# A change to a kernel

A Trainium2 kernel in raw Bass. Each change is traced through the code before it is run; then its result is given, and at the end why.

## The inputs

From the reference program:

~~~python
kernel_name = 'mk_prb_d1_jaxref_r4_e43d69'
_drawn_inputs = setup_inputs
def setup_inputs(seed: int=0):
    np.random.seed(seed)
    _w = jnp.asarray
    def _L0_attn_setup():
        import jax, jax.numpy as jnp
        import numpy as np
        import math
        D_MODEL = 256
        NUM_HEADS = 16
        D_HEAD = D_MODEL // NUM_HEADS
        N_FREQ = D_HEAD // 2 + 1
        COMPRESSION_RATIO = 0.5
        def _spectral_filter(t, mask):
            tf = jnp.fft.rfft(t, axis=-1)
            tf = tf * mask
            return jnp.fft.irfft(tf, n=t.shape[-1], axis=-1).astype(t.dtype)
        key = jax.random.key(seed)
        k_x, k_qkv, k_out, k_b, k_m = jax.random.split(key, 5)
        B, S = (2, 512)
        x = jax.random.normal(k_x, (B, S, D_MODEL), dtype=jnp.float32)
        w_qkv = jax.random.normal(k_qkv, (D_MODEL, 3 * D_MODEL), dtype=jnp.float32) / math.sqrt(D_MODEL)
        w_out = jax.random.normal(k_out, (D_MODEL, D_MODEL), dtype=jnp.float32) / math.sqrt(D_MODEL)
        b_out = jax.random.normal(k_b, (D_MODEL,), dtype=jnp.float32) * 0.01
        init_logit = math.log(COMPRESSION_RATIO / (1.0 - COMPRESSION_RATIO))
        mask_logits = init_logit + 0.1 * jax.random.normal(k_m, (N_FREQ,), dtype=jnp.float32)
        return {'x': x, 'w_qkv': w_qkv, 'w_out': w_out, 'b_out': b_out, 'mask_logits': mask_logits}
    _L0_attn_in = _L0_attn_setup()
    def _L0_ffn_setup():
        import jax, jax.numpy as jnp
        import numpy as np
        import math
        BETA = 0.9
        THRESHOLD = 1.0
        NUM_STEPS = 5
        ALPHA = 2.0
        @jax.custom_vjp
        def spike_fn(u):
            return (u > 0).astype(u.dtype)
        def _spike_fwd(u):
            return (spike_fn(u), u)
        def _spike_bwd(u, g):
            s = jnp.pi / 2.0 * ALPHA * u
            return (g * (ALPHA / 2.0) / (1.0 + s * s),)
        spike_fn.defvjp(_spike_fwd, _spike_bwd)
        key = jax.random.key(seed)
        k1, k2, k3 = jax.random.split(key, 3)
        n_embd = 256
        x = jax.random.normal(k1, (4, 512, n_embd), dtype=jnp.float32)
        W_fc = jax.random.normal(k2, (4 * n_embd, n_embd), dtype=jnp.float32) / math.sqrt(n_embd)
        W_proj = jax.random.normal(k3, (n_embd, 4 * n_embd), dtype=jnp.float32) / math.sqrt(4 * n_embd)
        return {'x': x, 'W_fc': W_fc, 'W_proj': W_proj}
    _L0_ffn_in = _L0_ffn_setup()
    _d = {'L0_attn_x': _L0_attn_in['x'], 'L0_attn_w_qkv': _L0_attn_in['w_qkv'], 'L0_attn_w_out': _L0_attn_in['w_out'], 'L0_attn_b_out': _L0_attn_in['b_out'], 'L0_attn_mask_logits': _L0_attn_in['mask_logits'], 'L0_ffn_W_fc': _L0_ffn_in['W_fc'], 'L0_ffn_W_proj': _L0_ffn_in['W_proj']}
    _x0 = _d['L0_attn_x']
    _d['L0_attn_x'] = jax.random.normal(jax.random.fold_in(jax.random.key(seed), 1), (2, 2048, 256), dtype=_x0.dtype)
    del _x0
    return _d
def setup_inputs(seed=0):
    import zlib
    import numpy as np
    out = dict(_drawn_inputs(seed))
    spreads = {}
    factors = {'L0_attn_b_out': 7.009, 'L0_attn_mask_logits': 35.705}
    for name, (base, spread) in spreads.items():
        noise = np.random.default_rng([zlib.crc32(name.encode()), seed]).standard_normal(out[name].shape)
        drawn = base * np.exp(spread * noise) if base else spread * noise
        out[name] = jnp.asarray(drawn.astype(out[name].dtype))
    for name, factor in factors.items():
        out[name] = (out[name] * factor).astype(out[name].dtype)
    return out
~~~

## The kernel

This version passes the check below. Parts that the changes do not touch are left out, as marked.

~~~python
from contextlib import ExitStack
import numpy as np
import concourse.bass as bass
from concourse import mybir
P = 128
B, S, D = 2, 2048, 256
H, DH = 16, 16
F = 4 * D
NF = DH // 2 + 1
TOK = B * S
KC = D // P
NT = TOK // P
TB = S // P
BLK = 512
NB = TOK // BLK
KT = BLK // P
QB = 2 * H * DH // P
FC = F // P
HALF = S // 2
ROWS = 4 * DH + 2
UNITS = 2 * TB
STEPS = 2 * TB
LEAD = 8
FIRST_MAX = 2 * (UNITS - LEAD)
ALONE = STEPS * (B * H - 1) + LEAD
LAG = 2
# ... lines 27 to 33 stand in the diff
SPIKES = 5
BETA = 0.9
EPS = 1e-5
SCALE = float(DH) ** -0.5
# ... lines 38 to 43 left out
def build(nc, x, wqk, wv, wout, bout, logits, wfc, wproj, basis, eye, out):
    with ExitStack() as ctx:
        def sb(name, shape, dt=F32):
            return ctx.enter_context(nc.sbuf_tensor(name, shape, dt))
        def sem(name):
            return ctx.enter_context(nc.semaphore(name))
        qk_dram = nc.dram_tensor("qk_scratch", [2, H, 2, DH, TOK], F32, kind="Internal").ap()
# ... lines 51 to 53 left out
        attnT = sb("attnT", [P, KC, TOK])
        counts = sb("counts", [P, NT, D], BF16)
        qst = [sb(f"qst{i}", [ROWS, S], F32R) for i in range(2)]
        kst = [sb(f"kst{i}", [ROWS, S], F32R) for i in range(2)]
        qup = sb("qup", [P, S], F32R)
        kup = [sb(f"kup{i}", [P, HALF], F32R) for i in range(2)]
        probs = sb("probs", [P, PS, HALF])
        vst = [sb(f"vst{i}", [P, TB, 32]) for i in range(2)]
        wfc_sb = sb("wfc_sb", [P, KC, F])
        wproj_sb = sb("wproj_sb", [P, FC, D])
        wout_sb = sb("wout_sb", [P, KC, D])
        bout_sb = sb("bout_sb", [P, D])
        ident = sb("ident", [P, P])
        relu_sb = sb("relu_sb", [P, FC, P])
        hid_sb = sb("hid_sb", [P, FC, P])
        y_sb = sb("y_sb", [P, D])
        lif = sb("lif", [P, 7, D])
        o_sb = sb("o_sb", [P, 2, TB // 2, 32])
        o_scaled = sb("o_scaled", [P, TB // 2, 32])
        o_turned = [sb(f"o_turned{i}", [P, D]) for i in range(2)]
        pmax = sb("pmax", [P, TB, 4])
# ... lines 75 to 77 left out
        rden = sb("rden", [P, TB // 2])
        stats = sb("stats", [P, KT, 6])
        meanvar = sb("meanvar", [P, KT, 2])
        rstd = sb("rstd", [P, 5, KT])
        carrier = sb("carrier", [P, 2])
        filt = sb("filt", [P, 3, NF])
# ... lines 84 to 92 stand in the diff
        wqk_raw = early[:, at:at + QB * D].rearrange("p (b d) -> p b d", b=QB)
        at += QB * D
        wqk_sb = early[:, at:at + KC * QB * P].rearrange("p (c e) -> p c e", c=KC)
        at += KC * QB * P
# ... lines 97 to 99 left out
        assert at + 2 * P <= NT * D // 2
        filter_acc = [filter_sb, early[:, at + P:at + 2 * P]]
        ends = [xnT[:, t // 4, (t % 4) * KT * D:(t % 4 + 1) * KT * D].rearrange("p (k d) -> p k d", k=KT) for t in range(NB)]
        ring = ctx.enter_context(nc.psum_tensor("ring", [P, 3, HALF], F32))
# ... lines 104 to 109 stand in the diff
            return ring[:, (4 * (g // 2) + g % 2) % 3, :]
        def unit_slot(g):
            return ring[:, (4 * (g // 2) + 2 + g % 2) % 3, :]
        mx = max_slot.rearrange("p (c e) -> p c e", c=2)
        proj_end = [ring[:, k, :].rearrange("p (k d) -> p k d", k=KT) for k in range(3)]
# ... lines 115 to 120 stand in the diff
        filt_act = sem("filt_act")
        filt_dve = sem("filt_dve")
        fold_done = sem("fold_done")
        fold_taken = sem("fold_taken")
        x_landed = [sem(f"x_landed{i}") for i in range(2)]
        ln_step = sem("ln_step")
        var_ready = sem("var_ready")
        std_ready = sem("std_ready")
        ln_done = sem("ln_done")
        tr_done = sem("tr_done")
        xb_ready = sem("xb_ready")
        xnt_copied = sem("xnt_copied")
# ... lines 133 to 141 stand in the diff
        kup_in = [sem(f"kup_in{i}") for i in range(2)]
        mx_ready = sem("mx_ready")
        mx_taken = sem("mx_taken")
        max_step = sem("max_step")
# ... lines 146 to 163 left out
        out_moved = [[sem(f"out_moved{b}_{half}") for half in range(2)] for b in range(B)]
        end_x = [sem(f"end_x{i}") for i in range(NB)]
# ... lines 166 to 170 left out
        x_blocks = x.rearrange("b (n k p) d -> (b n) p k d", k=KT, p=P)
        out_blocks = out.rearrange("b (n k p) d -> (b n) p k d", k=KT, p=P)
        def use(i, k):
            return USES * i + 2 + k
        DOWN, UP_A, UP_B = range(USES)
        def qk_psum(w):
            return banks[:, w % QK_BANKS, :]
# ... lines 178 to 192 stand in the diff
                    sp.dma_start(zero_dram[r:r + 1, c * HALF:(c + 1) * HALF],
                                 probs[0:1, 3, :]).then_inc(zero_out, 16)
            def store_block(t):
                for w in range(QB):
# ... lines 197 to 204 stand in the diff
                    for dup in range(2):
                        r = (2 * part + dup) * DH
                        sp.dma_start(qst[b][r:r + DH, :].bitcast(F32), qk_dram[0, h, part, :, tok]).then_inc(stack_in[b], 16)
                for dup in range(2):
                    r = dup * 2 * DH
                    src = qk_dram[1, h, :, :, tok].rearrange("r d t -> (r d) t")
                    sp.dma_start(kst[b][r:r + 2 * DH, :].bitcast(F32), src).then_inc(stack_in[b], 16)
            def load_upper_keys(h, b):
                for dup in range(2):
                    r = SIDE + dup * 2 * DH
                    src = qk_dram[1, h, :, :, b * S:(b + 1) * S].rearrange("r d (u c e) -> (r d) u c e", u=2, c=2)
                    sp.dma_start(kup[b][r:r + 2 * DH, :].rearrange("p (u e) -> p u e", u=2).bitcast(F32),
                                 src[:, :, 1, :]).then_inc(kup_in[b], 16)
            def load_upper_queries(h, b, half):
                cols = slice(half * HALF, (half + 1) * HALF)
                for part in range(2):
                    for dup in range(2):
                        r = SIDE + (2 * part + dup) * DH
                        src = qk_dram[0, h, part, :, b * S + half * HALF:b * S + (half + 1) * HALF]
                        sp.dma_start(qup[r:r + DH, cols].bitcast(F32), src).then_inc(qup_in[half], 16)
            def store_shift(n, b, half):
                sp.wait_ge(shift_turned, n + 1)
                cols = slice(half * HALF, (half + 1) * HALF)
                dst = qst[b][4 * DH:ROWS, cols].rearrange("r (t j q) -> r t j q", j=4, q=32)
                for j in range(4):
                    sp.dma_start(dst[:, :, j, :].bitcast(F32), shiftT[32 * j:32 * j + 16, :]).then_inc(shift_in, 16)
            def move_output(i, half):
                n, h, b = 2 * i + half, i // 2, i % 2
                sp.wait_ge(out_turned, n + 1)
                row, col = h * DH % P, b * S + half * HALF
                dst = attnT[row:row + DH, h * DH // P, col:col + HALF].rearrange("e (t j q) -> e t j q", j=4, q=32)
# ... lines 236 to 270 stand in the diff
                    sp.wait_ge(exp_done, STEPS * i + 2)
                    load_stack(h + b, 1 - b)
                    load_upper_keys(h + b, 1 - b)
                    load_upper_queries(h + b, 1 - b, 0)
                if i:
                    move_output(i - 1, 1)
                store_shift(2 * i + 1, b, 1)
                if not last:
                    sp.wait_ge(mx_ready, FIRST_MAX + STEPS * i + LEAD)
                    load_upper_queries(h + b, 1 - b, 1)
                else:
                    sp.wait_ge(misc_full, use(i - 1, UP_B) + 1)
                    for t in range(NB):
                        sp.dma_start(ends[t], x_blocks[t]).then_inc(end_x[t], 16)
                move_output(i, 0)
                if not last:
                    store_shift(2 * i + 2, 1 - b, 0)
# ... lines 288 to 293 left out
            for t in range(NB):
                sp.wait_ge(end_sum, t + 1)
                sp.dma_start(out_blocks[t], ends[t]).then_inc(end_out, 16)
            sp.wait_ge(end_out, 16 * NB)
        @block.gpsimd
        def _(pool):
            pool.memset(probs[0:1, 3, :], 0.0).then_inc(preset, 1)
            pool.wait_ge(preset, 1)
            pool.memset(lif[:, 4, :], 0.0).then_inc(preset, 1)
            for i in range(2):
                pool.wait_ge(preset, 2 + 3 * i)
                pool.memset(kst[i][4 * DH:ROWS, :].bitcast(F32), 1.0).then_inc(preset, 1)
                pool.wait_ge(preset, 3 + 3 * i)
                pool.memset(vst[i][:, :, DH:DH + 1], 1.0).then_inc(preset, 1)
                pool.wait_ge(preset, 4 + 3 * i)
                pool.memset(vst[i][:, :, DH + 1:32], 0.0).then_inc(preset, 1)
            pool.sem_inc(tr_done, 2)
            pool.sem_inc(xnt_copied, 2)
            pool.sem_inc(lo_done, QK_BANKS)
# ... lines 313 to 320 stand in the diff
            with pool.Fori(0, NB // 2) as n:
                for p in range(2):
                    t = 2 * n + p
                    pool.wait_ge(xb_ready, t + 1)
                    pool.tensor_copy(xnT[:, :, bass.ds(t * BLK, BLK)], xb[:, p]).then_inc(xnt_copied, 1)
            def stage_v(h, b, after):
                pool.wait_ge(pv_done, after)
                pool.tensor_copy(vst[b][:, :, 0:DH],
                                 v_all[:, b * TB:(b + 1) * TB, bass.ds(h * DH, DH)]).then_inc(vst_ready, 1)
            pool.wait_ge(v_taken, NB + 1)
# ... lines 331 to 333 left out
            def square(tile, part, k):
                c = slice(part * FC // 2, (part + 1) * FC // 2)
                pool.wait_ge(misc_taken, use(tile - 1, k) + 1)
                pool.tensor_tensor(hid_sb[:, c], relu_sb[:, c], relu_sb[:, c], ALU.mult).then_inc(squared, 1)
            square(0, 0, UP_A)
            def head(h, b, last=False):
# ... lines 340 to 348 left out
                for step in range(1, SPIKES):
# ... lines 350 to 352 left out
                    pool.tensor_tensor(mem, upd, spks[(step + 1) % 2], ALU.subtract).then_inc(lif_step, 1)
# ... lines 354 to 362 left out
                pool.tensor_copy(counts[:, bass.ds(i, 1), :].rearrange("p a d -> p (a d)"), acc).then_inc(lif_done, 1)
# ... lines 364 to 371 left out
        def _(act):
            act.wait_ge(logits_in, 16)
            act.activation(filt[:, 1, :], filt[:, 0, :], ACT.Exp, scale=-1.0).then_inc(filt_act, 1)
            def deviation(t):
                act.wait_ge(var_ready, t + 1)
                act.activation(rstd[:, 1, :], rstd[:, 0, :], ACT.Sqrt).then_inc(std_ready, 1)
            def take_transposed(t, p):
                act.wait_ge(tr_done, t + 1 + 2)
# ... lines 380 to 390 stand in the diff
                               ACT.Copy).then_inc(v_taken, 1)
            deviation(0)
            take_transposed(0, 0)
            act.wait_ge(fold_done, 1)
# ... lines 395 to 413 stand in the diff
                act.wait_ge(pv_done, g + 1)
                act.activation(probs[:, s % PS, :], score_slot(g), ACT.Exp, scale=SCALE).then_inc(exp_done, 1)
            def take_up(tile, part, k):
                act.wait_ge(misc_full, use(tile - 1, k) + 1)
                act.wait_ge(squared, 2 * tile + part + 1)
                act.activation(relu_sb[:, part * FC // 2:(part + 1) * FC // 2, :],
                               misc.rearrange("p (f t) -> p f t", f=FC // 2), ACT.Relu).then_inc(misc_taken, 1)
            def head(h, b, last=False):
                i = 2 * h + b
                for s in range(FIRST, STEPS + FIRST):
                    if s == 10:
                        take_up(i, 1, UP_B)
                    if s == 26:
                        act.wait_ge(misc_full, use(i, DOWN) + 1)
                        act.wait_ge(lif_done, i + 1)
                        act.activation(y_sb[:], misc[:, 0:D], ACT.Copy).then_inc(misc_taken, 1)
                    if s == 34 and not last:
                        take_up(i + 1, 0, UP_A)
# ... lines 432 to 441 stand in the diff
                for b in range(B):
                    head(h, b)
            head(H - 1, 0)
            head(H - 1, 1, last=True)
        @block.tensor
        def _(pe):
            def transpose_block(t, p):
                pe.wait_ge(ln_done, t + 1)
                for c in range(KC):
                    for k in range(KT):
                        mm = pe.transpose(even_slot[:, c * BLK + k * P:c * BLK + (k + 1) * P],
                                          x_norm[:, p, k, c * P:(c + 1) * P], ident[:])
                mm.then_inc(tr_done, 1)
            def fold_filter():
                pe.wait_ge(const_in, 48)
                pe.wait_ge(filt_dve, NF + 2)
                for w in range(QB):
                    for c in range(KC):
                        mm = pe.matmul(odd_slot[:, c * BLK + w * P:c * BLK + (w + 1) * P],
                                       wqk_raw[:, w, c * P:(c + 1) * P], filter_acc[(NF - 1) % 2],
# ... lines 462 to 469 stand in the diff
                pe.wait_ge(xb_ready, t + 1)
                for w in range(QB):
                    pe.wait_ge(lo_done, QB * t + w + 1)
                    for c in range(KC):
                        mm = pe.matmul(qk_psum(w), wqk_sb[:, c, w * P:(w + 1) * P], xb[:, p, c, :],
                                       start=(c == 0), stop=(c == KC - 1))
                        if c == KC - 1:
                            mm.then_inc(qk_ready, 1)
                        if n is not None:
                            first_max(n + 2 * w + c)
            def project_v(t, p, n=None):
                pe.wait_ge(v_taken, t + 1)
                for k in range(KT):
                    for c in range(KC):
                        mm = pe.matmul(odd_slot[:, k * D:(k + 1) * D], xb[:, p, c, k * P:(k + 1) * P], wv_sb[:, c, :],
                                       start=(c == 0), stop=(c == KC - 1))
                        if k == KT - 1 and c == KC - 1:
                            mm.then_inc(v_ready, 1)
                        if n is not None:
                            first_max(n + 2 * k + c)
            def next_transpose(t, p):
                pe.wait_ge(xb_ready, t)
                transpose_block(t, p)
            pe.wait_ge(ident_in, 16)
# ... lines 494 to 517 stand in the diff
                pe.matmul(slot[:, 0:BLK], qst[b][0:SIDE, toks], kst[b][0:SIDE, 2 * part * BLK:(2 * part + 1) * BLK],
                          start=True, stop=True)
                pe.matmul(slot[:, BLK:2 * BLK], qup[SIDE:2 * SIDE, toks], kup[b][SIDE:2 * SIDE, part * BLK:(part + 1) * BLK],
                          start=True, stop=True).then_inc(mx_ready, 1)
            def scores(g, s, b):
                half, kt = s // TB, s % TB
                for c in range(2):
                    q = half * HALF + c * BLK
                    mm = pe.matmul(score_slot(g)[:, c * BLK:(c + 1) * BLK], kst[b][:, kt * P:(kt + 1) * P],
                                   qst[b][:, q:q + BLK], start=True, stop=True)
                mm.then_inc(score_ready, 1)
            def times_v(g, s, b):
                half, kt = s // TB, s % TB
                quarters = probs[:, s % PS, :].rearrange("p (t j q) -> p j t q", j=4, q=32)
                pe.wait_ge(exp_done, g + 1 + 2)
                for j in range(4):
                    mm = pe.matmul(po[32 * j:32 * (j + 1), half * D:(half + 1) * D], vst[b][:, kt, :],
                                   quarters[:, j], start=(kt == 0), stop=(kt == TB - 1))
# ... lines 536 to 538 left out
            def pair(h, b, s, last=False, beside=lambda: None):
                i = 2 * h + b
                g = STEPS * i + s
                ahead = s < LEAD or not last
                mb = b if s < LEAD else 1 - b
# ... lines 544 to 550 stand in the diff
                    pe.wait_ge(qup_in[1], 64 * (i + 2))
                if scored:
                    if s % STEPS == 0:
                        pe.wait_ge(shift_in, 64 * (2 * i + (3 if s else 1)))
                    if s == TB:
# ... lines 556 to 563 left out
                        elif x:
                            pe.wait_ge(exp_done, x + 2)
                        scores(x, x % STEPS, sb_)
# ... lines 567 to 572 stand in the diff
                        pe.wait_ge(mx_taken, taken(g - 1))
                    maxima(g, (s - LEAD) % UNITS, mb)
                if ahead:
                    pe.wait_ge(exp_done, g + 3)
                    maxima(g + 1, (s + 1 - LEAD) % UNITS, mb)
                for v in (s - LAG, s - LAG + 1):
                    if v >= 0 and (v < STEPS or not last):
                        if v % TB == 0:
                            pe.wait_ge(po_taken, 2 * i + v // TB)
                            pe.wait_ge(vst_ready, i + 1 + v // STEPS)
                        times_v(STEPS * i + v, v % STEPS, b if v < STEPS else 1 - b)
            def up(tile, f):
                for c in range(KC):
                    mm = pe.matmul(misc[:, (f % 4) * P:(f % 4 + 1) * P], wfc_sb[:, c, f * P:(f + 1) * P],
                                   xnT[:, c, tile * P:(tile + 1) * P], start=(c == 0), stop=(c == KC - 1))
                return mm
            def down(f):
                return pe.matmul(misc[:, 0:D], hid_sb[:, f, :], wproj_sb[:, f, :],
                                 start=(f == 0), stop=(f == FC - 1))
            def head(h, b, last=False):
                i = 2 * h + b
                def beside(s):
                    if s == 6:
                        up(i, 6)
                    if s == 8:
                        up(i, 7).then_inc(misc_full, 1)
# ... lines 599 to 604 stand in the diff
                    if s == 18:
                        pe.wait_ge(squared, 2 * i + 4)
                        down(4)
# ... lines 608 to 621 left out
                        pe.wait_ge(misc_taken, use(i, UP_B))
                        up(i + 1, 4)
                    if s == 36:
# ... lines 625 to 634 stand in the diff
                    pe.wait_ge(lo_done, QB * NB + QK_BANKS)
                    up(0, 0)
                    up(0, 1)
# ... lines 638 to 645 left out
                pair(0, 0, s, beside=lambda: first_up(s))
            for h in range(H - 1):
                for b in range(B):
# ... lines 649 to 654 stand in the diff
                    pe.wait_ge(end_sum, t - 2)
                for k in range(KT):
                    tok = t * BLK + k * P
                    for c in range(KC):
                        mm = pe.matmul(proj_end[t % 3][:, k, :], attnT[:, c, tok:tok + P], wout_sb[:, c, :],
                                       start=(c == 0), stop=(c == KC - 1))
                mm.then_inc(end_proj, 1)
# ... lines 662 to 670 stand in the diff
                dve.wait_ge(ln_step, base + 1)
                dve.memset(carrier[:, 0:1], 0.0)
                for k in range(KT):
                    last = dve.bn_aggr(meanvar[:, k, :], stats[:, k, :])
# ... lines 675 to 680 stand in the diff
                dve.tensor_tensor(rstd[:, 3, :], rstd[:, 2, :], rstd[:, 2, :], ALU.mult).then_inc(ln_step, 1)
                dve.wait_ge(ln_step, base + 4)
                dve.tensor_tensor(rstd[:, 4, :], rstd[:, 3, :], rstd[:, 0, :], ALU.mult).then_inc(ln_step, 1)
                dve.wait_ge(ln_step, base + 5)
# ... lines 685 to 696 stand in the diff
                dve.wait_ge(filt_dve, 1)
                dve.reciprocal(filt[:, 0, :], filt[:, 2, :]).then_inc(filt_dve, 1)
                dve.wait_ge(filt_dve, 2)
                dve.wait_ge(const_in, 48)
                for f in range(NF):
                    to, gate = filter_acc[f % 2], filt[:, 0, f:f + 1]
                    if f == 0:
                        dve.tensor_scalar(to, basis_sb[:, f, :], gate, None, ALU.mult).then_inc(filt_dve, 1)
                    else:
                        dve.wait_ge(filt_dve, f + 2)
# ... lines 707 to 713 stand in the diff
                unit = (s - LEAD) % UNITS
                tile, first = unit // 2, 2 * (unit % 2)
# ... lines 716 to 729 stand in the diff
                    dve.tensor_reduce(nmax[:], pmax[:, half * 8:half * 8 + 8, :], AX, ALU.max,
                                      negate=True).then_inc(max_step, 1)
                if link == 1:
                    dve.wait_ge(max_step, 2 * n + 1)
                    dve.tensor_copy(shift[:, 0:8].bitcast(F32R), nmax[:]).then_inc(max_step, 1)
                if link == 2:
                    dve.wait_ge(max_step, 2 * n + 2)
                    dve.tensor_tensor(shift[:, 8:16].bitcast(F32R), nmax[:], shift[:, 0:8],
                                      ALU.subtract).then_inc(shift_split, 1)
                if link == 3:
                    dve.wait_ge(shift_split, n + 1)
                    if n:
                        dve.wait_ge(shift_in, 64 * n)
                    else:
                        dve.wait_ge(shift_blank, 1)
# ... lines 745 to 773 stand in the diff
                dve.transpose(o_sb[:, half, :, :].rearrange("p t e -> p (t e)"),
                              po[:, half * D:(half + 1) * D]).then_inc(po_taken, 1)
            def normalise_output(h, b, half):
                n = 2 * (2 * h + b) + half
                dve.wait_ge(po_taken, n + 1)
                dve.reciprocal(rden[:], o_sb[:, half, :, DH]).then_inc(den_ready, 1)
                dve.wait_ge(den_ready, n + 1)
                dve.tensor_tensor(o_scaled[:, :, 0:DH], o_sb[:, half, :, 0:DH],
                                  rden[:, :].rearrange("p (t a) -> p t a", a=1).broadcast_to([P, TB // 2, DH]),
# ... lines 783 to 790 left out
            def end_bias_of(t):
                dve.wait_ge(end_x[t], 16)
                dve.tensor_tensor(ends[t], ends[t], bout_sb[:, :].rearrange("p (k d) -> p k d", k=1).broadcast_to([P, KT, D]),
# ... lines 794 to 801 left out
            def head(h, b, last=False):
                i = 2 * h + b
                for s in range(FIRST, STEPS + FIRST):
                    g = STEPS * i + s
                    if s == TB + LAG:
# ... lines 807 to 809 left out
                    for half, start in ((1, LEAD), (0, LEAD + TB)):
                        if s == start and (half or not last):
                            for link in range(4):
                                split_shift(link, 2 * i + 2 - half, half, FIRST_MAX + g)
                    if s < LEAD or not last:
                        unit_max(g, s)
# ... lines 816 to 822 stand in the diff
                            end_base_of(t)
                    if s == STEPS + LAG + 1:
                        normalise_output(h, b, 1)
# ... lines 826 to 830 left out
            for t in range(NB):
                if t + 2 < NB:
# ... lines 833 to 836 left out
def filter_basis():
    e = np.arange(DH)
    one = np.zeros((NF, DH, DH))
    for f in range(NF):
        weight = 1.0 if f in (0, DH // 2) else 2.0
        one[f] = weight / DH * np.cos(2 * np.pi * f * (e[:, None] - e[None, :]) / DH)
    full = np.zeros((P, NF, P), np.float32)
    for g in range(P // DH):
        full[g * DH:(g + 1) * DH, :, g * DH:(g + 1) * DH] = one.transpose(1, 0, 2)
    return full
def kernel(L0_attn_x, L0_attn_w_qkv, L0_attn_w_out, L0_attn_b_out, L0_attn_mask_logits, L0_ffn_W_fc, L0_ffn_W_proj):
# ... lines 848 to 850 left out
    wqk = w_qkv[:, 0:2 * D].T.reshape(QB, P, D).transpose(1, 0, 2)
    arrays = {
# ... lines 853 to 855 left out
        "wout": np.asarray(L0_attn_w_out),
        "bout": np.asarray(L0_attn_b_out),
        "logits": np.asarray(L0_attn_mask_logits),
        "wfc": np.asarray(L0_ffn_W_fc).T,
        "wproj": np.asarray(L0_ffn_W_proj).T,
# ... lines 861 to 865 left out
    args = {
        name: nc.dram_tensor(name, a.shape, mybir.dt.from_np(a.dtype), kind="ExternalInput").ap()
# ... lines 868 to 873 left out
~~~

## The check

Each version is built for the chip and then run in the instruction-level simulator with its race detector on. The run must end, and the outputs must be finite and agree with the reference within bounds. A version can fail by a data race, a semaphore race, a deadlock, NaN or inf, wrong values, a read of memory that it has not written, or a refusal by the build. The simulator fills memory that was never written with NaN and refuses most reads of bytes that still belong to an earlier tile.

## Change 1, to the kernel above

~~~diff
--- before.py
+++ after.py
@@ -27,7 +27,7 @@
 FIRST = 6
 PS = 4
 QK_BANKS = 2
-AHEAD = [0, 4, 8, 8]
+PIECE = 6 * 16
 USES = 3
 STACK = 6 * 16
 SIDE = 4 * DH
@@ -84,9 +84,10 @@
         x_in = attnT[:, 0, 0:2 * KT * D].rearrange("p (b k d) -> p b k d", b=2, k=KT)
         x_norm = attnT[:, 0, 2 * KT * D:4 * KT * D].rearrange("p (b k d) -> p b k d", b=2, k=KT)
         xb = probs[:, 0:2, :].rearrange("p b (c t) -> p b c t", c=KC)
-        hilo = [t.rearrange("p (c t) -> p c t", c=2) for t in
-                (probs[:, 2, :], probs[:, 3, :], relu_sb[:, :, :].rearrange("p f t -> p (f t)"),
-                 hid_sb[:, :, :].rearrange("p f t -> p (f t)"))]
+        hilo = [[t.rearrange("p (c t) -> p c t", c=2) for t in
+                 (probs[:, 2, :], probs[:, 3, :], relu_sb[:, :, :].rearrange("p f t -> p (f t)"),
+                  hid_sb[:, :, :].rearrange("p f t -> p (f t)"))],
+                [attnT[:, 1, w * HALF:(w + 1) * HALF].rearrange("p (c t) -> p c t", c=2) for w in range(QB)]]
         early = counts[:, :, :].bitcast(F32).rearrange("p a b -> p (a b)")
         basis_sb = early[:, 0:NF * P].rearrange("p (f e) -> p f e", f=NF)
         at = NF * P
@@ -104,6 +105,10 @@
         banks = ctx.enter_context(nc.psum_tensor("banks", [P, 2, BLK], F32))
         po, misc = banks[:, 0, :], banks[:, 1, :]
         even_slot, max_slot, odd_slot = (ring[:, k, :] for k in range(3))
+        def first_part(n):
+            if n < 2 * TB:
+                return n % TB // 2, n // TB * 2 + n % 2
+            return n // 4, n % 4
         def score_slot(g):
             if g >= ALONE:
                 return ring[:, (2 * ALONE + g - ALONE) % 3, :]
@@ -115,6 +120,8 @@
         ident_in = sem("ident_in")
         logits_in = sem("logits_in")
         const_in = sem("const_in")
+        wfc_in = sem("wfc_in")
+        wproj_in = sem("wproj_in")
         late_in = sem("late_in")
         preset = sem("preset")
         zero_out = sem("zero_out")
@@ -133,9 +140,10 @@
         qk_ready = sem("qk_ready")
         hi_ready = sem("hi_ready")
         lo_done = sem("lo_done")
-        stored = [sem(f"stored{i}") for i in range(QB)]
+        stored = [[sem(f"stored{i}_{k}") for k in range(2)] for i in range(QB)]
         v_ready = sem("v_ready")
         v_taken = sem("v_taken")
+        first_in = sem("first_in")
         stack_in = [sem(f"stack_in{i}") for i in range(2)]
         blank_in = sem("blank_in")
         qup_in = [sem(f"qup_in{i}") for i in range(2)]
@@ -178,15 +186,13 @@
         block = ctx.enter_context(nc.Block())
         @block.sync
         def _(sp):
-            def load_x(t, p):
-                sp.dma_start(x_in[:, p], x_blocks[t]).then_inc(x_landed[p], 16)
-            load_x(0, 0)
+            sp.dma_start(x_in[:, 0], x_blocks[0]).then_inc(x_landed[0], 16)
             sp.dma_start(filt[:, 0, :], logits.partition_broadcast(P)).then_inc(logits_in, 16)
             sp.dma_start(ident[:], eye).then_inc(ident_in, 16)
             sp.dma_start(basis_sb, basis).then_inc(const_in, 16)
             sp.dma_start(wqk_raw, wqk).then_inc(const_in, 16)
             sp.dma_start(wv_sb, wv.rearrange("(c p) e -> p c e", p=P)).then_inc(const_in, 16)
-            load_x(1, 1)
+            sp.dma_start(x_in[:, 1], x_blocks[1]).then_inc(x_landed[1], 16)
             sp.wait_ge(preset, 1)
             for r in range(2):
                 for c in range(2):
@@ -197,8 +203,8 @@
                     g = w % 2
                     sp.wait_ge(lo_done, QB * t + w + 1 + QK_BANKS)
                     for part in range(2):
-                        dst = qk_dram[w // 2, g * 8:(g + 1) * 8, part, :, bass.ds(t * BLK, BLK)]
-                        sp.dma_start(dst, hilo[w][:, part, :]).then_inc(stored[w], 16)
+                        dst = qk_dram[w // 2, g * 8:(g + 1) * 8, part, :, t * BLK:(t + 1) * BLK]
+                        sp.dma_start(dst, hilo[t % 2][w][:, part, :]).then_inc(stored[w][t % 2], 16)
             def load_stack(h, b):
                 tok = slice(b * S, (b + 1) * S)
                 for part in range(2):
@@ -236,35 +242,39 @@
                 for j in range(4):
                     src = o_turned[half][32 * j:32 * j + DH, :].rearrange("e (t q) -> e t q", q=32)
                     sp.dma_start(dst[:, :, j, :], src).then_inc(out_moved[b][half], 16)
-            def next_x(t, p):
-                sp.wait_ge(ln_done, t + 1)
-                load_x(t + 2, p)
-            with sp.Fori(0, NB // 4) as n:
-                for p in range(2):
-                    next_x(2 * n + p, p)
-                    store_block(2 * n + p)
-            for t in range(NB // 2, NB):
-                if t < NB - 2:
-                    next_x(t, t % 2)
-                if t == NB // 2:
-                    for w in range(QB):
-                        sp.wait_ge(stored[w], 32 * (NB // 2 + 1))
+            def load_first(piece):
+                for w in range(QB):
+                    for k in range(2):
+                        sp.wait_ge(stored[w][k], 32 * (piece + 1))
+                cols = slice(piece * HALF, (piece + 1) * HALF)
+                for part in range(2):
+                    for dup in range(2):
+                        r = (2 * part + dup) * DH
+                        sp.dma_start(qst[0][r:r + DH, cols].bitcast(F32), qk_dram[0, 0, part, :, cols]).then_inc(first_in, 16)
+                for dup in range(2):
+                    r = dup * 2 * DH
+                    sp.dma_start(kst[0][r:r + 2 * DH, cols].bitcast(F32),
+                                 qk_dram[1, 0, :, :, cols].rearrange("r d t -> (r d) t")).then_inc(first_in, 16)
+            for t in range(NB):
+                store_block(t)
+                if t == 2:
                     sp.wait_ge(zero_out, 64)
-                    load_stack(0, 0)
                     sp.dma_start(qst[0][4 * DH:ROWS, :].bitcast(F32), zero_dram).then_inc(blank_in, 16)
+                    load_first(0)
+                if t == 4:
+                    load_first(1)
+                if t == 5:
+                    sp.dma_start(wfc_sb[:], wfc.rearrange("(c p) e -> p c e", p=P)).then_inc(wfc_in, 16)
                     load_upper_keys(0, 0)
                     load_upper_queries(0, 0, 1)
-                store_block(t)
-                if t == NB // 2:
-                    sp.dma_start(wfc_sb[:], wfc.rearrange("(c p) e -> p c e", p=P)).then_inc(late_in, 16)
-                if t == NB // 2 + 1:
-                    sp.dma_start(wproj_sb[:], wproj.rearrange("(c p) e -> p c e", p=P)).then_inc(late_in, 16)
-                if t == NB // 2 + 2:
-                    sp.dma_start(wout_sb[:], wout.rearrange("(c p) e -> p c e", p=P)).then_inc(late_in, 16)
-                    sp.dma_start(bout_sb[:], bout.partition_broadcast(P)).then_inc(late_in, 16)
-            store_shift(0, 0, 0)
+                if t == NB - 2:
+                    store_shift(0, 0, 0)
+            sp.dma_start(wproj_sb[:], wproj.rearrange("(c p) e -> p c e", p=P)).then_inc(wproj_in, 16)
+            sp.dma_start(wout_sb[:], wout.rearrange("(c p) e -> p c e", p=P)).then_inc(late_in, 16)
+            sp.dma_start(bout_sb[:], bout.partition_broadcast(P)).then_inc(late_in, 16)
             for w in range(QB):
-                sp.wait_ge(stored[w], 32 * (NB + 1))
+                for k in range(2):
+                    sp.wait_ge(stored[w][k], 32 * (NB // 2))
             def head(h, b, last=False):
                 i = 2 * h + b
                 if not last:
@@ -313,8 +323,6 @@
             pool.sem_inc(mx_taken, 2)
             pool.sem_inc(exp_done, 2)
             pool.sem_inc(pv_done, PS)
-            for w in range(QB):
-                pool.sem_inc(stored[w], 32)
             pool.sem_inc(squared, 2)
             for free in (v_taken, lif_done):
                 pool.sem_inc(free, 1)
@@ -380,11 +388,14 @@
                 act.wait_ge(xnt_copied, t + 1)
                 act.activation(xb[:, p], even_slot.rearrange("p (c e) -> p c e", c=KC),
                                ACT.Copy).then_inc(xb_ready, 1)
-            def take_high(t):
-                for w in range(QB):
-                    act.wait_ge(qk_ready, QB * t + w + 1)
-                    act.wait_ge(stored[w], 32 * (t + 1))
-                    act.activation(hilo[w][:, 0, :].bitcast(F32R), qk_psum(w), ACT.Copy).then_inc(hi_ready, 1)
+            def load_x(t):
+                act.wait_ge(ln_done, t - 1)
+                act.dma_start(x_in[:, t % 2], x_blocks[t]).then_inc(x_landed[t % 2], 16)
+            def take_high(t, w):
+                act.wait_ge(qk_ready, QB * t + w + 1)
+                if t > 1:
+                    act.wait_ge(stored[w][t % 2], 32 * (t // 2))
+                act.activation(hilo[t % 2][w][:, 0, :].bitcast(F32R), qk_psum(w), ACT.Copy).then_inc(hi_ready, 1)
             def take_v(t):
                 act.wait_ge(v_ready, t + 1)
                 act.activation(v_all[:, bass.ds(t * KT, KT), :], odd_slot.rearrange("p (k d) -> p k d", k=KT),
@@ -395,19 +406,21 @@
             act.activation(wqk_sb, odd_slot.rearrange("p (c e) -> p c e", c=KC), ACT.Copy).then_inc(fold_taken, 1)
             deviation(1)
             act.wait_ge(zero_out, 64)
-            with act.Fori(0, NB // 4) as n:
-                for p in range(2):
-                    t = 2 * n + p
-                    take_high(t)
-                    take_transposed(t + 1, 1 - p)
-                    deviation(t + 2)
-                    take_v(t)
-            for t in range(NB // 2, NB):
-                take_high(t)
+            load_x(2)
+            for t in range(NB):
+                for w in range(QB):
+                    take_high(t, w)
+                    if t == 4 and w == 1:
+                        deviation(6)
                 if t < NB - 1:
                     take_transposed(t + 1, (t + 1) % 2)
-                if t < NB - 2:
+                if t < NB - 3:
+                    load_x(t + 3)
+                if t < 4:
                     deviation(t + 2)
+                if t == 4:
+                    deviation(7)
+                    act.activation(filt[:, 1, 0:1], filt[:, 0, 0:1], ACT.Exp)
                 take_v(t)
             def exponentials(g, s):
                 act.wait_ge(score_ready, g + 1)
@@ -432,10 +445,12 @@
                     if s < STEPS or not last:
                         exponentials(STEPS * i + s, s)
             act.wait_ge(xnt_copied, NB + 2)
-            for w in range(QB):
-                act.wait_ge(stored[w], 32 * (NB + 1))
             for s in range(FIRST):
+                if s in (2, 3):
+                    act.wait_ge(stored[s - 2][0], 32 * (NB // 2))
                 if s == 4:
+                    for w in (2, 3):
+                        act.wait_ge(stored[w][0], 32 * (NB // 2))
                     take_up(0, 0, UP_A)
                 exponentials(s, s)
             for h in range(H - 1):
@@ -462,8 +477,13 @@
                                        start=True, stop=True)
                 mm.then_inc(fold_done, 1)
             def first_max(n):
-                tile, chunk, c = n // 4, n % 4, n % 2
+                (tile, chunk), c = first_part(n), n % 2
                 pe.wait_ge(mx_taken, n + 1)
+                if n == 0:
+                    pe.wait_ge(preset, 8)
+                    pe.wait_ge(blank_in, 16)
+                if n in (0, TB):
+                    pe.wait_ge(first_in, PIECE * (1 + n // TB))
                 pe.matmul(mx[:, c, :], qst[0][:, tile * P:(tile + 1) * P], kst[0][:, chunk * BLK:(chunk + 1) * BLK],
                           start=True, stop=True).then_inc(mx_ready, 1)
             def project_qk(t, p, n=None):
@@ -494,24 +514,11 @@
             transpose_block(0, 0)
             fold_filter()
             pe.wait_ge(fold_taken, 1)
-            with pe.Fori(0, NB // 4) as n:
-                for p in range(2):
-                    t = 2 * n + p
-                    project_qk(t, p)
-                    next_transpose(t + 1, 1 - p)
-                    project_v(t, p)
-            chunk = 0
-            for t in range(NB // 2, NB):
-                units = AHEAD[t - NB // 2]
-                if units and not chunk:
-                    pe.wait_ge(stack_in[0], STACK)
-                    pe.wait_ge(blank_in, 16)
-                    pe.wait_ge(preset, 8)
-                project_qk(t, t % 2, chunk if units else None)
+            for t in range(NB):
+                project_qk(t, t % 2, TB * (t - 5) if t > 4 else None)
                 if t < NB - 1:
                     next_transpose(t + 1, (t + 1) % 2)
-                project_v(t, t % 2, chunk + 2 * QB if units > QB else None)
-                chunk += 2 * units
+                project_v(t, t % 2, TB * (t - 5) + 8 if t > 4 else None)
             def maxima(g, unit, b):
                 tile, part = unit // 2, unit % 2
                 slot, toks = unit_slot(g), slice(tile * P, (tile + 1) * P)
@@ -544,7 +551,7 @@
                 sb_ = b if s < STEPS else 1 - b
                 scored = s < STEPS or not last
                 if s == LEAD and ahead:
-                    pe.wait_ge(stack_in[mb], STACK * (h + 1 + b))
+                    pe.wait_ge(stack_in[mb], STACK * (h + 1))
                     pe.wait_ge(kup_in[mb], 32 * (h + 1 + b))
                     pe.wait_ge(qup_in[0], 64 * (i + 1))
                 if s == LEAD + TB and ahead:
@@ -567,6 +574,7 @@
                 beside()
                 if ahead:
                     if g == 0:
+                        pe.wait_ge(v_taken, NB + 1)
                         pe.wait_ge(kup_in[0], 32)
                         pe.wait_ge(qup_in[1], 64)
                     else:
@@ -599,6 +607,8 @@
                     if s == 10:
                         pe.wait_ge(misc_taken, use(i, DOWN))
                         pe.wait_ge(squared, 2 * i + 3)
+                        if i == 0:
+                            pe.wait_ge(wproj_in, 16)
                         down(0)
                     if s in (12, 14, 16):
                         down((s - 10) // 2)
@@ -625,10 +635,7 @@
                         up(i + 1, 5)
                 for s in range(FIRST, STEPS + FIRST, 2):
                     pair(h, b, s, last, lambda: beside(s))
-            for n in range(chunk, 2 * (UNITS - LEAD)):
-                first_max(n)
-            pe.wait_ge(v_taken, NB + 1)
-            pe.wait_ge(late_in, 64)
+            pe.wait_ge(wfc_in, 16)
             pe.wait_ge(xnt_copied, NB + 2)
             def first_up(s):
                 if s == 0:
@@ -649,6 +656,7 @@
                     head(h, b)
             head(H - 1, 0)
             head(H - 1, 1, last=True)
+            pe.wait_ge(late_in, 32)
             for t in range(NB):
                 pe.wait_ge(out_moved[t * BLK // S][t * BLK % S // HALF], 64 * H)
                 if t >= 3:
@@ -662,9 +670,9 @@
         @block.vector
         def _(dve):
             LN_LINKS = 7
-            def normalise(t, n, p):
-                base = LN_LINKS * t
-                dve.wait_ge(x_landed[p], 16 * (n + 1))
+            def block_stats(t):
+                base, p = LN_LINKS * t, t % 2
+                dve.wait_ge(x_landed[p], 16 * (t // 2 + 1))
                 for k in range(KT):
                     last = dve.bn_stats(stats[:, k, :], x_in[:, p, k, :])
                 last.then_inc(ln_step, 1)
@@ -675,6 +683,8 @@
                 last.then_inc(ln_step, 1)
                 dve.wait_ge(ln_step, base + 2)
                 dve.tensor_scalar(rstd[:, 0, :], meanvar[:, :, 1], EPS, None, ALU.add).then_inc(var_ready, 1)
+            def block_rstd(t):
+                base = LN_LINKS * t
                 dve.wait_ge(std_ready, t + 1)
                 dve.reciprocal(rstd[:, 2, :], rstd[:, 1, :]).then_inc(ln_step, 1)
                 dve.wait_ge(ln_step, base + 3)
@@ -685,12 +695,18 @@
                 dve.tensor_scalar(rstd[:, 3, :], rstd[:, 4, :], -0.5, 1.5, ALU.mult, ALU.add).then_inc(ln_step, 1)
                 dve.wait_ge(ln_step, base + 6)
                 dve.tensor_tensor(rstd[:, 4, :], rstd[:, 3, :], rstd[:, 2, :], ALU.mult).then_inc(ln_step, 1)
-                dve.wait_ge(ln_step, base + 7)
+            def block_scale(t):
+                p = t % 2
+                dve.wait_ge(ln_step, LN_LINKS * t + 7)
                 dve.wait_ge(tr_done, t + 1)
                 for k in range(KT):
                     last = dve.tensor_scalar(x_norm[:, p, k, :], x_in[:, p, k, :], meanvar[:, k, 0:1],
                                              rstd[:, 4, k:k + 1], ALU.subtract, ALU.mult)
                 last.then_inc(ln_done, 1)
+            def normalise(t):
+                block_stats(t)
+                block_rstd(t)
+                block_scale(t)
             def build_filter():
                 dve.wait_ge(filt_act, 1)
                 dve.tensor_scalar(filt[:, 2, :], filt[:, 1, :], 1.0, None, ALU.add).then_inc(filt_dve, 1)
@@ -707,7 +723,7 @@
                         dve.scalar_tensor_tensor(out=to, in0=basis_sb[:, f, :], scalar=gate, in1=filter_acc[1 - f % 2],
                                                  op0=ALU.mult, op1=ALU.add).then_inc(filt_dve, 1)
             def first_max(n):
-                tile, chunk = n // 4, n % 4
+                tile, chunk = first_part(n)
                 dve.wait_ge(mx_ready, n + 1)
                 dve.tensor_reduce(pmax[:, tile, chunk:chunk + 1], mx[:, n % 2, :], AX, ALU.max).then_inc(mx_taken, 1)
             def unit_max(g, s):
@@ -716,14 +732,10 @@
                 dve.wait_ge(mx_ready, FIRST_MAX + g + 1)
                 dve.tensor_reduce(pmax[:, tile, first:first + 2],
                                   unit_slot(g).rearrange("p (c e) -> p c e", c=2), AX, ALU.max).then_inc(mx_taken, 1)
-            def low_parts(t, n=None):
-                for w in range(QB):
-                    if n is not None:
-                        for c in range(2):
-                            first_max(n + 2 * w + c)
-                    dve.wait_ge(hi_ready, QB * t + w + 1)
-                    dve.tensor_tensor(hilo[w][:, 1, :].bitcast(F32R), qk_psum(w), hilo[w][:, 0, :],
-                                      ALU.subtract).then_inc(lo_done, 1)
+            def low_part(t, w):
+                dve.wait_ge(hi_ready, QB * t + w + 1)
+                dve.tensor_tensor(hilo[t % 2][w][:, 1, :].bitcast(F32R), qk_psum(w), hilo[t % 2][w][:, 0, :],
+                                  ALU.subtract).then_inc(lo_done, 1)
             def split_shift(link, n, half, chunks=None):
                 if link == 0:
                     dve.wait_ge(mx_taken, chunks + 2)
@@ -745,29 +757,27 @@
                     dve.transpose(shiftT[:], shift[:]).then_inc(shift_turned, 1)
             dve.memset(o_scaled[:, :, DH:32], 0.0).then_inc(o_blank, 1)
             dve.memset(shift[:, 16:32], 0.0).then_inc(shift_blank, 1)
-            normalise(0, 0, 0)
+            normalise(0)
             build_filter()
-            normalise(1, 0, 1)
-            with dve.Fori(0, NB // 4) as n:
-                for p in range(2):
-                    t = 2 * n + p
-                    low_parts(t)
-                    normalise(t + 2, n + 1, p)
-            chunk = 0
-            for t in range(NB // 2, NB):
-                units = AHEAD[t - NB // 2]
-                low_parts(t, chunk if units else None)
-                if t < NB - 2:
-                    normalise(t + 2, t // 2 + 1, t % 2)
+            normalise(1)
+            for t in range(NB):
+                for w in range(QB):
+                    if t > 4:
+                        for n in range(2):
+                            first_max(TB * (t - 5) + 2 * w + n)
+                    low_part(t, w)
+                    if t == 4 and w < 3:
+                        (block_stats, block_rstd, block_scale)[w](6)
+                if t < 4:
+                    normalise(t + 2)
+                if t == 4:
+                    normalise(7)
                 if t == NB - 1:
                     for link in range(4):
                         split_shift(link, 0, 0, 2 * TB)
-                if units > QB:
-                    for n in range(chunk + 2 * QB, chunk + 2 * units):
-                        first_max(n)
-                chunk += 2 * units
-            for n in range(chunk, 2 * (UNITS - LEAD)):
-                first_max(n)
+                if t > 4:
+                    for n in range(8):
+                        first_max(TB * (t - 5) + 8 + n)
             def take_output(h, b, half):
                 n = 2 * (2 * h + b) + half
                 dve.wait_ge(pv_done, (n + 1) * TB + PS)
@@ -816,7 +826,7 @@
                     if s == TB + LAG + 1:
                         normalise_output(h, b, 0)
                     if last and s == TB + LAG + 1:
-                        dve.wait_ge(late_in, 64)
+                        dve.wait_ge(late_in, 32)
                         for t in range(NB):
                             end_bias_of(t)
                         for t in range(2):
~~~

### Trace

1. The hunks, in order.
 - Constants: `AHEAD` is dropped and `PIECE = 6 * 16` is added.
 - `hilo` gets a second set of four buffers in `attnT[:, 1]`, indexed by `t % 2`.
 - `first_part(n)` gives a new order for the first maxima.
 - `wfc_in` and `wproj_in` are split out of `late_in`; `stored` becomes `[w][k]`; `first_in` is new.
 - SP: loops are unrolled, x loads 2 to 7 leave the queue, `load_first(piece)` replaces `load_stack(0, 0)`, and `store_shift(0, 0, 0)` moves to t = 6.
 - Pool: the `stored` presets go.
 - ACT: issues x loads, runs `take_high(t, w)`, adds a warming Exp on `filt`, and moves the `stored` waits.
 - PE: new waits in `first_max`, unrolled blocks, `STACK * (h + 1)`, and a moved `v_taken` wait.
 - DVE: `normalise` is split in three and interleaved with `low_part`; the late wait is 32.

2. `attnT[:, 1]` has 4096 columns, and four buffers of `HALF` = 1024 fill it exactly. `x_in` and `x_norm` take 2048 + 2048 of `attnT[:, 0]`, so nothing overlaps. `move_output` reaches chunk 1 only when `h * DH // P` is 1, at h = 8. By then SP has passed `sp.wait_ge(stored[w][k], 32 * (NB // 2))` = 128, which is four blocks × two DMAs × 16.

3. Could a `stored` wait mix blocks? Store 2 increments `stored[w][0]` only after `take_high(2, w)` has waited for 32, the total from block 0. Block 4 waits for 64 and block 6 for 96. Two generations are therefore never in flight on one of these semaphores. `load_first(0)` needs 32 on both parities (blocks 0 and 1). `load_first(1)` needs 64 on both (blocks 2 and 3). The counts match the columns loaded, 0:1024 and 1024:2048.

4. Reuse of the first hilo set: `probs` 2 and 3 are overwritten by exponentials at s = 2 and 3, and ACT waits there on `stored[s - 2][0]` at 128. `relu_sb` is written by `take_up(0, 0, UP_A)` after both w = 2 and 3 waits; `hid_sb` follows through `misc_taken`. Closed.

5. x loads: ACT's `load_x(t)` waits `ln_done` at t − 1, so block t − 2 has been scaled out of that buffer. `load_x(2)` needs 1, after `deviation(0)` and `deviation(1)`. `load_x(7)` at t = 4 needs 6; DVE reaches `normalise(5)` at t = 3. `deviation(6)` after `take_high(4, 1)` needs `block_stats(6)`, which follows `low_part(4, 0)`; `block_rstd(6)` follows `low_part(4, 1)`. `block_scale(6)` needs `tr_done` 7, which is preset 2 plus blocks 0 to 4. No cycle.

6. The warming Exp reads `filt[:, 0]`, last written by the DVE reciprocal. ACT has passed `fold_done`, which PE posts after `filt_dve` reaches NF + 2. It writes `filt[:, 1]`, already consumed by DVE. Ordered.

7. `first_part`: n = 0..15 gives tiles 0..7 with chunks 0 and 1 (piece 0 only). n = 16..31 gives the same tiles with chunks 2 and 3 (keys of piece 1). n = 32..47 gives tiles 8..11. `unit_max` at s = 0 starts at unit 24, tile 12. All 64 entries are covered.

8. `store_shift(0, 0, 0)` at t = 6 waits for `shift_turned` 1. DVE gives it at t = 7 after `low_part(7, 3)`, and block 7's high parts need only `stored[w][1]` at 96, already issued. The needed `mx_taken` 34 covers n = 0..31. The write touches query columns 0:1024, while n = 32..47 reads columns 1024:1536. No deadlock and no overlap.

9. `stack_in`: without the initial load, bank 0 first counts at head (0, 1), and `STACK * (h + 1)` gives 96 there; bank 1 at head (0, 0) also 96. `late_in` is now two DMAs, 32. `wfc_in` and `wproj_in` are one each. The moved `v_taken` wait precedes `maxima(0)`, whose slot is ring 2, the odd slot; `scores(0)` uses ring 0. The lines guarding `scores(1)` in ring 1 are left out.

10. `first_in`: each `load_first` issues four `qst[0]` DMAs and two `kst[0]` DMAs, 96 in all. PE waits `PIECE * (1 + n // TB)`: 96 at n = 0 and 192 at n = 16. Can the first wait be met by anything but piece 0? Piece 0 is issued after `store_block(2)`. SP then runs `store_block(3)` and `store_block(4)`, which wait only on `lo_done`, and `load_first(1)` waits only on `stored`. None of these observes `first_in`.

11. Does another engine order piece 0's completion before piece 1's issue? The only printed wait on `first_in` is PE's at n = 0, inside `project_qk(5)`. Piece 1 needs only `lo_done` up to block 4 and stores 2 and 3, all of which PE permits before reaching that wait. So twelve DMAs of 16 can be outstanding on one semaphore when PE waits for 96. Five from piece 0 plus one from piece 1 satisfies it.

12. Does one SP queue order them? The Trainium skill's DMA page states that completion is not FIFO per issuing engine, and that a shared semaphore across two in-flight DMAs can let an earlier count pass before its data landed. Nothing closes this. PE could read `qst[0]` or `kst[0]` of piece 0 while its DMA is still writing. The wait at 192 is sound, being the total.

13. Comparison with neighbouring semaphores: `const_in` and `zero_out` are waited at their totals; `x_landed` and `stored` have a consumer between generations; `end_x` has one semaphore per block. `first_in` alone has a partial wait across two unseparated batches.

14. Weighing: layouts, slot reuse, counts and the progress order hold on the printed lines. The fault is the 96 wait on `first_in`, which increments of piece 1 can meet. The unsafe overlap is possible in every normal order of issue, since piece 1 is released before the wait. A data race on the stack would be its consequence, but the ambiguous wait is the first defect. The forecast is a semaphore race; the remaining chance of passing lies in a detector that takes same-queue DMAs as ordered.

Verdict before the run: it fails with a semaphore race (chance of passing: 24 in 100).

### Result

The version failed with a semaphore race.

~~~text
SemaphoreRace: SP (I-148) increments semaphore 134:first_in from 96 to 112 and is not ordered after PE (I-6711)'s wait for it >= 96, which can be met by SP (I-110) (incremented it to 16), SP (I-111) (incremented it to 32), SP (I-112) (incremented it to 48), SP (I-113) (incremented it to 64), SP (I-114) (incremented it to 80), SP (I-115) (incremented it to 96) and also by SP (I-111) (incremented it to 32), SP (I-112) (incremented it to 48), SP (I-113) (incremented it to 64), SP (I-114) (incremented it to 80), SP (I-115) (incremented it to 96) and this update: on hardware the wait may pass after either.
~~~

## Trying a fix

Steps 10 to 12 found it: I-110 to I-115 are piece 0's six DMAs, I-148 is piece 1's first, and I-6711 is PE's wait for 96 at n = 0. Each piece needs its own semaphore, waited at its total; delaying piece 1 would constrain SP instead.

~~~diff
--- before.py
+++ after.py
@@ -144,5 +144,5 @@
         v_ready = sem("v_ready")
         v_taken = sem("v_taken")
-        first_in = sem("first_in")
+        first_in = [sem(f"first_in{i}") for i in range(2)]
         stack_in = [sem(f"stack_in{i}") for i in range(2)]
         blank_in = sem("blank_in")
@@ -251,9 +251,9 @@
                     for dup in range(2):
                         r = (2 * part + dup) * DH
-                        sp.dma_start(qst[0][r:r + DH, cols].bitcast(F32), qk_dram[0, 0, part, :, cols]).then_inc(first_in, 16)
+                        sp.dma_start(qst[0][r:r + DH, cols].bitcast(F32), qk_dram[0, 0, part, :, cols]).then_inc(first_in[piece], 16)
                 for dup in range(2):
                     r = dup * 2 * DH
                     sp.dma_start(kst[0][r:r + 2 * DH, cols].bitcast(F32),
-                                 qk_dram[1, 0, :, :, cols].rearrange("r d t -> (r d) t")).then_inc(first_in, 16)
+                                 qk_dram[1, 0, :, :, cols].rearrange("r d t -> (r d) t")).then_inc(first_in[piece], 16)
             for t in range(NB):
                 store_block(t)
@@ -484,5 +484,5 @@
                     pe.wait_ge(blank_in, 16)
                 if n in (0, TB):
-                    pe.wait_ge(first_in, PIECE * (1 + n // TB))
+                    pe.wait_ge(first_in[n // TB], PIECE)
                 pe.matmul(mx[:, c, :], qst[0][:, tile * P:(tile + 1) * P], kst[0][:, chunk * BLK:(chunk + 1) * BLK],
                           start=True, stop=True).then_inc(mx_ready, 1)
~~~

Each element of `first_in` receives only its piece's six increments, 96 in all, so piece 1 can no longer meet the wait at n = 0; n = 16 selects element 1. Later stores on `stored` follow ACT's wait for the earlier generation, so those partial counts stay safe. One more semaphore must fit the 256 on the core, of which some are reserved. The first run stopped early, so a slot or ordering fault behind left-out lines, such as the guard of `scores(1)`, could still show. Chance of passing: 82 in 100.

The patched version passed the check.

The run confirms that the race on `first_in` is gone and that no second fault appears under this check; it was not run on a chip. The patch cures the fault: each count of 96 names one piece's loads. It adds no wait, so piece 1 still need not wait for PE, and costs one semaphore. No other printed place needs mending. The pass covers the change's remaining hunks together, proving none of them alone.

## Why change 1 failed

The rule for a wait for at least a count: an increment that the wait did not count is safe when it is ordered after the wait, or after the increments that the wait counted. Neither order held for piece 1.

Before the change, `load_stack(0, 0)` was a single batch on `stack_in[0]`, and PE waited for its whole `STACK`; the next batch on that semaphore waited for `exp_done` at 34, which is reached only after that wait.

A chip is exposed too. The Trainium skill's DMA page says completion is not FIFO per issuing engine, and that two in-flight DMAs on one semaphore can let a count pass before the earlier data landed. PE could then read stack rows of piece 0 before they land (not run).

The trace in hindsight. The forecast was right, and steps 10 to 12 decided it. Step 11 is false in "The only printed wait on `first_in` is PE's at n = 0": `if n in (0, TB)` also waits at n = 16, for 192; the argument survives. Step 8 is false in "need only `stored[w][1]` at 96": `take_high` also waits `qk_ready`, 29 to 32 for block 7. Step 9 left `scores(1)` open because its lines are left out; the patched version's pass finds no fault there in the simulator, nor in the `stored` and `stack_in` counts. Step 14 says too much in "piece 1 is released before the wait": store 3 and the last `lo_done` of block 4 need not be complete by then, so PE can also reach the wait first; the fault is that nothing orders the two.

To carry over. When two batches increment one semaphore, as the pieces of a split load may, check that something orders the later batch's increments after the wait on the earlier batch's count, or after the increments which that wait counts; a shared issuing queue does not make that count identify the earlier DMAs.
